# A change to a kernel

A Trainium2 kernel in Tile. Each change is traced through the code before it is run; then its result is given, and at the end why.

## The inputs

From the reference program:

~~~python
kernel_name = 'mk_conv_seq_d2_conv_nchw128_68a323'
~~~

The reference program's inputs, by name, type and shape:

~~~text
x: float32 [4, 128, 128, 128]
L0_conv_ln1_g: float32 [128]
L0_conv_ln1_b: float32 [128]
L0_conv_w_qkv: float32 [128, 384]
L0_conv_w_out: float32 [128, 128]
L0_conv_b_out: float32 [128]
L0_conv_ln2_g: float32 [128]
L0_conv_ln2_b: float32 [128]
L0_conv_w_p0: float32 [128, 256]
L0_conv_b_p0: float32 [256]
L0_conv_dw_k: float32 [256, 1, 5, 5]
L0_conv_bn_g: float32 [256]
L0_conv_bn_b: float32 [256]
L0_conv_w_p2: float32 [256, 128]
L0_conv_b_p2: float32 [128]
L1_conv_w1: float32 [128, 128, 3, 3]
L1_conv_w2: float32 [128, 128, 3, 3]
L1_conv_gamma1: float32 [128]
L1_conv_beta1: float32 [128]
L1_conv_gamma2: float32 [128]
L1_conv_beta2: float32 [128]
~~~

## The kernel

This version passes the check below. Parts that the changes do not touch are left out, as marked.

~~~python
from contextlib import ExitStack, nullcontext
import concourse.bass as bass
import concourse.tile as tile
from concourse import bass_isa, mybir
from concourse.masks import make_identity
from concourse._compat import with_exitstack
F32 = mybir.dt.float32
F8 = mybir.dt.float8e4
AF = mybir.ActivationFunctionType
ALU = mybir.AluOpType
AX = mybir.AxisListType
P = 128
HEADS = 4
HD = P // HEADS
RS = 16
STEP = RS - 2
NR = (P - RS) // STEP + 1
NT = RS * RS
RB = 4
LB = 8
NBLK = P // RB
NU2 = NBLK // 2
QW = P + 2
LN_EPS = 1e-5
BN_EPS = 1e-5
ROUND = 12582912.0
N_TAPS = 25
MAX_SCORE = 64.0
GR = 16
CW = P // 2
KD = 2 * (GR + 4)
NCK = 8
NG = P // GR + 1
UW = 4 * NG * CW - CW
MANUAL = {mybir.EngineType.PE, mybir.EngineType.Activation, mybir.EngineType.DVE, mybir.EngineType.SP}
def row_chunks(start, stop, n=RB):
    return [(r, min(n, stop - r)) for r in range(start, stop, n)]
# ... lines 38 to 65 left out
):
    nc = tc.nc
    B = x.shape[0]
    PSUM = bass.MemoryType.PSUM
    tag = "s" if safe else "f"
    const = ctx.enter_context(tc.tile_pool(name=f"const_{tag}", bufs=1))
    dram = ctx.enter_context(
        tc.tile_pool(name=f"dram_{tag}", bufs=1, space=bass.MemoryType.DRAM)
    )
    xf_d = [dram.tile([P, P * P], F32, name=f"xf_d{b}") for b in range(B)]
    y2_d = [dram.tile([2 * GR, 2 * P, NG, CW], F32, name=f"y2_d{b}") for b in range(B - 1)]
    y2_d.append(dram.tile([P + 4, 2, 2 * P, CW], F32, name=f"y2_d{B - 1}"))
    cv_d = [dram.tile([P // GR, 2 * P, GR * P], F32, name=f"cv_d{b}") for b in range(B)]
    dw_d = dram.tile([2 * NCK, KD, 3, 16 * 32], F32, name="dw_d")
    pad_d = dram.tile([2 * GR + 3, 7, 2 * P], F32, name="pad_d")
    band_d = dram.tile([32, 3, KD, 2 * P], F32, name="band_d")
    c1_d = [dram.tile([P, P * P], F32, name=f"c1_d{b}") for b in range(B - 1)]
    id_d = [dram.tile([P, P * P], F32, name=f"id_d{b}") for b in range(B)]
    vectors, used = const.tile([P, 25], F32, name="vectors"), [0]
    def vector(v, name):
        n = v.shape[0] // P
        t = vectors[:, used[0] : used[0] + n]
        used[0] += n
        nc.sync.dma_start(out=t, in_=v.rearrange("(h p) -> p h", p=P))
        return t
    nc.scalar.preload_act_table_set("natural_log_exp_and_others")
    ident = const.tile([P, P], F32, name="ident")
    make_identity(nc, ident)
    ones = const.tile([P, HD], F32, name="ones")
# ... lines 95 to 98 left out
    wqkv = const.tile([P, 3 * P], F32, name="wqkv")
    nc.sync.dma_start(out=wqkv, in_=w_qkv)
    g1, b1 = vector(ln1_g, "g1"), vector(ln1_b, "b1")
    wo = const.tile([P, P], F32, name="wo")
    nc.sync.dma_start(out=wo, in_=w_out)
    bo = vector(b_out, "bo")
    g2, b2 = vector(ln2_g, "g2"), vector(ln2_b, "b2")
    wp0 = const.tile([P, 2, P], F32, name="wp0")
    nc.sync.dma_start(out=wp0, in_=w_p0.rearrange("p (h m) -> p h m", h=2))
    bp0 = vector(b_p0, "bp0")
    with (
        tc.tile_pool(name=f"prep_{tag}", bufs=1) as prep,
        tc.tile_pool(name=f"ps_p_{tag}", bufs=1, space=PSUM) as ps_p,
    ):
        center = prep.tile([P, P], F32, name="center")
        nc.vector.tensor_scalar(center, ident, -1.0 / P, None, ALU.add)
        nc.vector.tensor_scalar(wqkv[:, :P], wqkv[:, :P], float(HD) ** -0.5, None, ALU.mult)
        pb = ps_p.tile([P, 8], F32, name="pb")
        nc.tensor.matmul(pb[:, 0:1], wqkv[:, :P], b1, start=True, stop=True)
        nc.vector.tensor_copy(qb, pb[:, 0:1])
        bv = prep.tile([P, 1], F32, name="bv")
# ... lines 120 to 128 left out
        for w in (wqkv, wp0.rearrange("p h m -> p (h m)")):
            n = w.shape[1]
            pw = ps_p.tile([P, 3 * P], F32, name="pw")
# ... lines 132 to 137 left out
    stp = sctx.enter_context(tc.tile_pool(name=f"st0_{tag}", bufs=1))
    st0 = stp.tile([P, NCK, 2, 4, len(units), 6], F32, name="st0")
    mvp = stp.tile([P, 2, NCK * 2 * 4], F32, name="mvp")
    def chunk_stats(k):
        flat = st0[:, k].rearrange("p a j n s -> p (a j) (n s)")
        for m in range(8):
            nc.vector.bn_aggr(mvp[:, :, 8 * k + m], flat[:, m, :])
    with ExitStack() as actx:
        pool = lambda name, bufs, **k: actx.enter_context(
            tc.tile_pool(name=f"{name}_{tag}", bufs=bufs, **k)
# ... lines 148 to 152 left out
        small = pool("small", 6)
        up, cp = pool("up", 3), pool("cp", 3)
        ps_s, ps_o, ps_m = (pool(n, k, space=PSUM) for n, k in (("ps_s", 1), ("ps_o", 1), ("ps_m", 3)))
        bctx = actx.enter_context(ExitStack())
        pool = lambda name, bufs: bctx.enter_context(tc.tile_pool(name=f"{name}_{tag}", bufs=bufs))
        xp, yp, sums = pool("xp", 2), pool("yp", 2), pool("sums", 1)
        att, attn_t, attn_v = pool("att", 2 if safe else 4), pool("attn_t", 2), pool("attn_v", 2)
        y2t = [[y2p.tile([P, RB, 2, CW], F32, name=f"y2_{h}{n}") for n in range(2)] for h in range(2)]
        stores = []
        xb, xr, yr, qs, kr, ob = {}, {}, {}, {}, {}, {}
        def scratch(n):
            return up.tile([P, UW], F32, name="u")[:, :n]
        def band_matrices():
            held = {}
            def zeros():
                zero = scratch(28 * CW)
                nc.gpsimd.memset(zero, 0.0)
                held["taps"] = taps = scratch(2 * P)[:N_TAPS]
                nc.sync.dma_start(out=taps, in_=dw_k.rearrange("c o i j -> (o i j) c"))
                n = (2 * GR + 3) * 7 * 2 * P // P
                nc.sync.dma_start(
                    out=pad_d.rearrange("y x c -> (y x c)").rearrange("(p n) -> p n", p=P),
                    in_=zero[:, :n],
                )
                held["zero"] = zero
            def edge(b, m, n, g):
                if b == B - 1:
                    d = y2_d[b][P + 2 :] if g else y2_d[b][0:2]
                    out = d.rearrange("r e c x -> (r e c x)").rearrange("(p n x) -> p n x", p=P, x=CW)
                else:
                    out = bass.AP(
                        y2_d[b].tensor, y2_d[b][m, 0, g, 0:1].offset,
                        [[n * NG * CW, P], [NG * CW, n], [1, CW]],
                    )
                nc.sync.dma_start(
                    out=out, in_=held["zero"][:, : n * CW].rearrange("p (n x) -> p n x", x=CW)
                )
            def padded_taps():
                for dy in range(5):
                    nc.sync.dma_start(
                        out=pad_d[GR - 1 + dy, 1:6, :], in_=held["taps"][5 * dy : 5 * dy + 5, :]
                    )
            def by_outputs(ro):
                for eo in range(2):
                    nc.sync.dma_start(
                        out=band_d[2 * ro + eo].rearrange("s (r e) c -> s r (e c)", e=2),
                        in_=bass.AP(
                            pad_d.tensor,
                            pad_d[GR - 1 - ro, 1 - eo, 0:1].offset,
                            [[4 * P, 3], [7 * 2 * P, GR + 4], [1, 4 * P]],
                        ),
                    )
            def load(c, s):
                by_m = scratch(32 * 64)[:KD].rearrange("p (m c) -> p m c", m=32)
                nc.sync.dma_start(
                    out=by_m, in_=band_d[:, s, :, c : c + 64].rearrange("m p c -> p m c")
                )
                held[c, s] = by_m
# ... lines 211 to 224 left out
            def several(*steps):
                def run_all():
                    for s in steps:
                        s()
                return run_all
# ... lines 230 to 243 left out
        def quantised(n, w):
            q = const.tile([P, 9, P], F8, name=f"wq{n}")
            ks = const.tile([P, 1], F32, name=f"kscale{n}")
            wq.append(q)
            kscale.append(ks)
            held = {}
            def load():
                held["w"] = scratch(9 * P)
                nc.sync.dma_start(out=held["w"], in_=w)
            def largest():
                am = small.tile([P, 1], F32, name="am", bufs=2)
                nc.vector.tensor_reduce(am, held["w"], AX.X, ALU.max, apply_absolute_value=True)
                held["row"] = row = rowp.tile([4, 256], F32, name="row")
                store(row[0:1, :P].rearrange("a p -> p a"), am)
            def spread():
                row = held["row"]
                held["am"] = dev.tile([P, 256], F32, name="rstd")[:, :P]
                nc.sync.dma_start(out=held["am"], in_=bass.AP(row.tensor, row.offset, [[0, P], [1, P]]))
            def scales():
                alpha = held["alpha"] = small.tile([P, 1], F32, name="alpha", bufs=2)
                nc.vector.tensor_reduce(alpha, held["am"], AX.X, ALU.max)
                nc.vector.tensor_scalar(alpha, alpha, 1e-12, None, ALU.add)
                nc.vector.tensor_scalar(ks, alpha, 1.0 / 105.0, None, ALU.mult)
                held["ra"] = small.tile([P, 1], F32, name="ra", bufs=2)
                nc.vector.reciprocal(held["ra"], alpha)
            def clip():
                nc.vector.tensor_scalar(held["w"], held["w"], held["ra"], 1.0, ALU.mult, ALU.min)
            def widen():
                nc.vector.tensor_scalar(held["w"], held["w"], -1.0, 7.0, ALU.max, ALU.mult)
            def to_int():
                nc.vector.tensor_scalar(held["w"], held["w"], ROUND, None, ALU.add)
            def to_f8():
                nc.vector.tensor_scalar(
                    q.rearrange("p t o -> p (t o)"), held["w"], ROUND, None, ALU.subtract, saturate=False
                )
            def clip_all():
                scales()
                clip()
            return [load, largest, spread, clip_all, widen, to_int, to_f8]
        def selector(room):
            sel = room[:, : 4 * P].rearrange("p (q m) -> p q m", m=P)
            firsts = ident[:, 0:P:32]
            nc.vector.tensor_copy(
                sel, bass.AP(firsts.tensor, firsts.offset, [firsts.ap[0], firsts.ap[1], [0, P]])
            )
            return sel
        def normalise(src, n, sel=None):
            held = {}
            w = n // 4
            def squares():
                held["sq"] = sq = work.tile([P, LB * P], F32, name="sq")
                nc.scalar.activation(sq[:, :n], src(), AF.Square)
            def variance():
                ps = ps_m.tile([P, 2, 256], F32, name="pm")
# ... lines 298 to 303 left out
                held["rstd"] = rstd = dev.tile([P, 256], F32, name="rstd")
# ... lines 305 to 310 left out
            def deviation():
                rstd = held.pop("rstd")[:, :w]
                nc.scalar.activation(rstd, rstd, AF.Ln, bias=eps_t)
                nc.scalar.activation(rstd, rstd, AF.Exp, scale=-0.5)
                if sel is not None:
                    held["rstd"] = rstd
                    return
                held["row"] = row = rowp.tile([4, 256], F32, name="row")
                nc.scalar.dma_start(out=row[:, :w], in_=rstd[0:P:32, :])
            def spread():
                if sel is not None:
                    rstd = held.pop("rstd")
                    held["all"] = [ps_m.tile([P, 2, n // 4], F32, name="pm") for _ in range(2)]
# ... lines 324 to 327 left out
                    held["xn"] = xnp.tile([P, LB * P], F32, name="xn")
                    return
                row = held.pop("row")
                held["xn"] = xn = xnp.tile([P, LB * P], F32, name="xn")
# ... lines 332 to 335 left out
            def scaled():
                xn = held.pop("xn")
                halves = [xn[:, hh * n // 2 : (hh + 1) * n // 2] for hh in range(2)]
                for hh, t in enumerate(halves):
                    by = held["all"][hh].rearrange("p q w -> p (q w)") if sel is not None else t
                    nc.vector.tensor_tensor(t, by, src()[:, hh * n // 2 : (hh + 1) * n // 2], ALU.mult)
                return halves
            return squares, variance, deviation, spread, scaled
        def store(out, in_):
            stores.append((out, in_))
        def flush(n, engine=nc.sync):
            for out, in_ in stores[:n]:
                engine.dma_start(out=out, in_=in_)
            del stores[:n]
        def product(out, w, v):
            for q in range(4):
                m = slice(32 * q, 32 * q + 32)
                nc.tensor.matmul(out[m], w[:, m], v, start=True, stop=True)
        def rows_of(t, r, n):
            return t[:, r : r + n, :].rearrange("p r c -> p (r c)")
        def windows(a, n):
            a = a[:, : n * P]
            return bass.AP(a.tensor, a.offset, [a.ap[0], [STEP, NR], [P, n], [1, RS]])
        def load_rows(pool, name, t, r, n):
            b, i = bands[t]
            xt = pool.tile([P, LB * P], F32, name=name)
            nc.sync.dma_start(
                out=xt[:, : n * P].rearrange("p (r c) -> p r c", c=P),
                in_=x[b, :, i * STEP + r : i * STEP + r + n, :],
            )
            return xt
        def row_blocks(t):
            return row_chunks(0 if bands[t][1] == 0 else 2, RS, LB)
        def load_ahead(t, n):
            if t + 1 < len(bands):
                nxt = row_blocks(t + 1)[n]
                xb[t + 1, nxt[0]] = load_rows(xp, "xt", t + 1, *nxt)
        def ln1_begin(t):
            b, i = bands[t]
            qs[t] = yp.tile([P, RS, P], F32, name="q")
            if i:
                nc.gpsimd.tensor_copy(rows_of(qs[t], 0, 2), rows_of(qs[t - 1], RS - 2, 2))
            for held, name in ((yr, "yr"), (kr, "kr")):
                held[t] = yp.tile([P, NR, RS, RS], F32, name=name)
                if i:
                    nc.gpsimd.tensor_copy(
                        held[t][:, :, 0:2, :], held[t - 1][:, :, RS - 2 :, :]
                    )
        def ln1_chunks(t, sel=None):
            chunks = []
            for at, (r, n) in enumerate(row_blocks(t)):
# ... lines 387 to 390 left out
                def second(r=r, n=n, at=at, held=held, scaled=scaled):
                    held["xn"] = scaled()
                    load_ahead(t, at)
                    for hh in range(2):
                        nc.gpsimd.tensor_copy(
                            yr[t][:, :, r + hh * n // 2 : r + (hh + 1) * n // 2, :],
                            windows(held["xn"][hh], n // 2),
                        )
                def project(m, hh, r=r, n=n // 2, held=held):
                    r = r + hh * n
                    pm = ps_m.tile([P, 512], F32, name="pm")
                    product(pm[:, : n * P], wqkv[:, m * P : (m + 1) * P], held["xn"][hh])
                    if m:
                        nc.scalar.copy(kr[t][:, :, r : r + n, :], windows(pm, n))
                    else:
                        nc.scalar.activation(
                            rows_of(qs[t], r, n), pm[:, : n * P], AF.Identity, bias=qb
                        )
# ... lines 409 to 413 left out
        def post_begin(t):
            b, i = bands[t]
            rows = RS if i == NR - 1 else STEP
            o = ob[t]
            if i:
                nc.gpsimd.tensor_tensor(o[:, 0:2, :], o[:, 0:2, :], ob[t - 1][:, RS - 2 :, :], ALU.add)
                nc.gpsimd.tensor_scalar(o[:, 0:2, :], o[:, 0:2, :], 0.5, 1.0, ALU.mult, ALU.mult)
            seam = o[:, :rows, STEP : STEP * NR].rearrange("p r (j c) -> p r j c", c=STEP)[:, :, :, 0:2]
            nc.gpsimd.tensor_scalar(seam, seam, 0.5, 1.0, ALU.mult, ALU.mult)
        def finished(t):
            return row_chunks(0, RS if bands[t][1] == NR - 1 else STEP, LB)
        def fetch(t, n):
            xr[t, n] = load_rows(rp, "xr", t, *finished(t)[n])
        def post_chunks(t, sel=None):
            b, i = bands[t]
            chunks = []
            for at, (r, n) in enumerate(finished(t)):
# ... lines 431 to 434 left out
                def project(hh, r=r, n=n, at=at, held=held):
                    if hh == 0:
                        held["xf"] = xfp.tile([P, LB * P], F32, name="xf")
                    px = slice(hh * n // 2 * P, (hh + 1) * n // 2 * P)
                    pm = ps_m.tile([P, 512], F32, name="pm")
# ... lines 440 to 449 left out
                def second(held=held, scaled=scaled):
                    held["xn"] = scaled()
                def p0(h, hh, r=r, n=n // 2, held=held):
                    row = i * STEP + r + hh * n
                    pm = ps_m.tile([P, 512], F32, name="pm")
# ... lines 455 to 484 left out
            return chunks
        def weights(wt, k, jj, n, dma):
            for half in range(2):
                dma(
                    out=wt[64 * half : 64 * half + KD].rearrange("p s c m -> p s (c m)"),
                    in_=dw_d[2 * k + half, :, :, 256 * jj : 256 * (jj + n)],
                )
        def depthwise(outs, wt, ut, n):
            for j in range(n // 4):
                for s, (a, z) in ((1, (0, CW)), (0, (1, CW)), (2, (0, CW - 1))):
                    for half in range(2):
                        hs = slice(64 * half, 64 * half + KD)
                        for q in range(4):
                            c = 4 * j + q
                            nc.tensor.matmul(
                                outs[half][32 * q : 32 * q + 32, j, :, a:z],
                                wt[hs, s, c, :], ut[hs, :, c, a + s - 1 : z + s - 1],
                                start=(s == 1), stop=(s == 2),
                            )
        def input_of(b, g, ng, ch, n, a, z):
            return bass.AP(
                y2_d[b].tensor,
                y2_d[b][GR * g + a, 0, ch, 0:1].offset,
                [[2 * P * CW, 2 * (z - a)], [GR * 2 * 2 * P * CW, ng], [1, n * CW]],
            )
        def conv_steps(n, ahead=2):
# ... lines 511 to 515 left out
            def load(at):
                k, jj, c = tiles[at]
                if c == 0:
                    W[k, jj] = up.tile([P, 3, 8, 32], F32, name="w")
                    weights(W[k, jj], k, jj, 1, nc.sync.dma_start)
                if b < B - 1:
                    t = scratch(UW)
                    U[at] = bass.AP(t.tensor, t.offset, [t.ap[0], [CW, ng], [NG * CW, nc_], [1, CW]])
                    for a, z in ((0, GR), (GR, GR + 4)):
                        for half, engine in enumerate((nc.sync, nc.scalar)):
                            src = y2_d[b][0, 32 * k + 16 * half + 8 * jj + c, 0, 0:1].offset
                            engine.dma_start(
                                out=t[64 * half + 2 * a : 64 * half + 2 * z],
                                in_=bass.AP(
                                    y2_d[b].tensor, src + (CW if a else 0),
                                    [[2 * P * NG * CW, 2 * (z - a)], [1, UW]],
                                ),
                            )
                    return
                ut = scratch(ng * nc_ * CW)
                U[at] = ut = ut.rearrange("p (g c x) -> p g c x", g=ng, c=nc_)
                for half in range(2):
                    ch = 32 * k + 16 * half + 8 * jj + c
                    for a, z in ((0, GR), (GR, GR + 4)):
                        nc.sync.dma_start(
                            out=ut[64 * half + 2 * a : 64 * half + 2 * z].rearrange(
                                "p g c x -> p g (c x)"
                            ),
                            in_=input_of(b, g0, ng, ch, nc_, a, z),
                        )
            def products(at):
                k, jj, c0 = tiles[at]
                ut, wt = U.pop(at), W[k, jj]
                if tail:
                    pc = score_banks(at, ng)
                else:
                    pc = [ps_m.tile([P, nj, ng, CW], F32, name="pm") for _ in range(2)]
                depthwise(pc, wt[:, :, c0:], ut, nc_)
                return pc
            def results(at, pc):
                k, jj, c0 = tiles[at]
                for half in range(2):
                    cv = cp.tile([P, nj, ng, CW], F32, name="c")
                    nc.scalar.copy(
                        cv.rearrange("p j g x -> p (j g x)"), pc[half].rearrange("p j g x -> p (j g x)")
                    )
                    for j in range(nj):
                        nc.vector.bn_stats(
                            st0[:, k, half, 2 * jj + c0 // 4 + j, n, :], cv[:, j].rearrange("p g x -> p (g x)")
                        )
                        ch = 32 * k + 16 * half + 8 * jj + c0 + 4 * j
                        store(
                            bass.AP(
                                cv_d[b].tensor,
                                cv_d[b][g0, ch, 0:1].offset,
                                [[CW, P], [2 * P * GR * P, ng], [1, CW]],
                            ),
                            cv[:, j],
                        )
            def begin():
                for at in range(ahead):
                    load(at)
            steps.append(begin)
            for at in range(len(tiles)):
                def one(at=at):
                    if at + ahead < len(tiles):
                        load(at + ahead)
                    while pending:
                        pending.pop(0)()
                    pc = products(at)
                    if tail:
                        pending.append(lambda: results(at, pc))
                    else:
                        results(at, pc)
                steps.append(one)
            return steps
        def score_banks(at, ng):
            sc = ps_s.tile([P, 2, 2, NT], F32, name=f"sc{at % 2}")
            return [
                sc[:, half].rearrange("p a n -> p (a n)").rearrange("p (j g x) -> p j g x", g=ng, x=CW)
                for half in range(2)
            ]
        def conv_rest(n, pool):
            b, g0, ng = units[n]
            tiles = [(k, jj) for k in range(NCK) for jj in range(2)]
            ahead = 6
            U, W = {}, {}
            def load(at, a, z, g, m):
                k, jj = tiles[at]
                for half, engine in enumerate((nc.sync, nc.gpsimd)):
                    engine.dma_start(
                        out=U[at][64 * half + 2 * a : 64 * half + 2 * z, g : g + m].rearrange(
                            "p g c x -> p g (c x)"
                        ),
                        in_=input_of(b, g0 + g, m, 32 * k + 16 * half + 8 * jj, 8, a, z),
                    )
            def begin(at):
                U[at] = pool.tile([P, ng, 8, CW], F32, name="ur", bufs=ahead)
                W[at] = pool.tile([P, 3, 8, 32], F32, name="wr", bufs=ahead)
                weights(W[at], *tiles[at], 1, nc.gpsimd.dma_start)
            for at in range(ahead):
                begin(at)
                load(at, 0, GR, 0, ng - 1)
                load(at, GR, GR + 4, 0, ng - 2)
            def step(at):
                k, jj = tiles[at]
                pc = score_banks(at, ng)
                depthwise(pc, W[at], U[at], 8)
                for half in range(2):
                    cv = cp.tile([P, 2, ng, CW], F32, name="c")
                    nc.scalar.copy(
                        cv.rearrange("p j g x -> p (j g x)"), pc[half].rearrange("p j g x -> p (j g x)")
                    )
                    for j in range(2):
                        nc.vector.bn_stats(
                            st0[:, k, half, 2 * jj + j, n, :], cv[:, j].rearrange("p g x -> p (g x)")
                        )
                        (nc.sync, nc.scalar)[half].dma_start(
                            out=bass.AP(
                                cv_d[b].tensor,
                                cv_d[b][g0, 32 * k + 16 * half + 8 * jj + 4 * j, 0:1].offset,
                                [[CW, P], [2 * P * GR * P, ng], [1, CW]],
                            ),
                            in_=cv[:, j],
                        )
            def run_all():
                for at in range(ahead):
                    load(at, 0, GR, ng - 1, 1)
                    load(at, GR, GR + 4, ng - 2, 2)
                for at in range(len(tiles)):
                    step(at)
                    if at % 2:
                        chunk_stats(at // 2)
                    if at + ahead < len(tiles):
                        begin(at + ahead)
                        load(at + ahead, 0, GR, 0, ng)
                        load(at + ahead, GR, GR + 4, 0, ng)
            return run_all
        def attention(t):
            b, i = bands[t]
            S = {}
            def begin():
                ob[t] = op.tile([P, RS, P], F32, name="ob")
            def queries(j, hs, r=0, n=RS):
                return qs[t][hs, r : r + n, j * STEP : j * STEP + RS]
            def region(src, j):
                return src[t][:, j].rearrange("p r c -> p (r c)")
            def values_in(j):
                two = range(j, min(j + 2, NR))
                pv = ps_m.tile([P, 2, 2, P], F32, name="pm")
                for m in range(len(two)):
                    for c in range(2):
                        product(
                            pv[:, m, c, :], region(yr, j + m)[:, c * P : (c + 1) * P], wqkv[:, 2 * P :]
                        )
                v = attn_v.tile([P, 2, 2, P], F32, name="v")
                nc.scalar.copy(v[:, : len(two)], pv[:, : len(two)])
                for m in range(len(two)):
                    S["v", j + m] = v[:, m]
            def scores(j):
                sc = [ps_s.tile([P, 2, 2, NT], F32, name=f"sc{p}") for p in range(2)]
# ... lines 677 to 685 left out
                for p in range(2):
                    pt = att.tile([P, 2, 2, NT], F32, name="pt")
                    nc.scalar.activation(pt, sc[p], AF.Exp)
                    S["pt", j].append(pt)
            def halves(j):
                S["sm", j] = []
                for p in range(2):
                    sm = sums.tile([P, 2, NT], F32, name=f"sm{p}")
                    pt = S["pt", j][p]
                    add = nc.vector.tensor_tensor if p else nc.gpsimd.tensor_tensor
                    add(sm, pt[:, :, 0, :], pt[:, :, 1, :], ALU.add)
                    S["sm", j].append(sm)
            def scores_safe(j):
                S["pt", j] = [att.tile([P, 2, 2, NT], F32, name="pt") for p in range(2)]
                qt = attn_t.tile([P, NT], F32, name="rd")
# ... lines 701 to 703 left out
                for h in range(HEADS):
                    hs = slice(h * HD, (h + 1) * HD)
                    sc = ps_s.tile([P, 2, 2, NT], F32, name=f"sc{h % 2}")
# ... lines 707 to 712 left out
                    nmax = small.tile([P, 2], F32, name="nmax")
                    nc.vector.tensor_reduce(nmax, sc[:, 0], AX.X, ALU.max, negate=True)
                    pr = attn_t.tile([P, 2, NT], F32, name="pr")
                    den = small.tile([P, 2], F32, name="den")
# ... lines 717 to 732 left out
            def values(j):
                pt, v = S.pop(("pt", j)), S.pop(("v", j))
                po = ps_o.tile([P, 2, NT], F32, name="po")
# ... lines 736 to 742 left out
                if not safe:
                    sm = S.pop(("sm", j))
                    for h in range(HEADS):
                        hs = slice(h * HD, (h + 1) * HD)
                        nc.tensor.matmul(
                            po[hs, 1, :], ones, sm[h // 2][:, h % 2, :], start=True, stop=True
                        )
                o, po_ = ob[t], po[:, 0, :].rearrange("p (r c) -> p r c", c=RS)
                new = o[:, :, j * STEP + 2 if j else 0 : j * STEP + RS]
                part = attn_t.tile([P, RS, 2], F32, name="part")
# ... lines 753 to 756 left out
                else:
                    rd = sums.tile([P, NT], F32, name="rd")
# ... lines 759 to 763 left out
                if j:
                    seam = o[:, :, j * STEP : j * STEP + 2]
                    nc.gpsimd.tensor_tensor(seam, seam, part, ALU.add)
            begin()
            if safe:
                return scores_safe, lambda j: None, values_in, values
            return scores, halves, values_in, values
        def beside(t, sel=None):
            one = list(early) if t else ln1_chunks(1)
            early[:] = ln1_chunks(t + 2) if t + 2 < T else []
            two = post_chunks(t - 1, sel) if t else []
            had = len(todo)
            if t >= 2:
                b, i = bands[t - 2]
                if i == NR - 1 and b < B - 1:
                    todo.extend(conv_steps(b))
                    share[0] = NR if b < B - 2 else 5
                elif b == B - 1 and i == 4:
                    todo.extend(conv_steps(B - 1))
                    share[0] = 7
            fresh = len(todo) > had
            n = len(todo) // share[0] if fresh else -(-len(todo) // max(share[0], 1))
            conv = [todo.pop(0) for _ in range(n if t < T else 0)]
            share[0] -= 1
            a1, a2 = one if one else ([None] * 9,) * 2
            b1, b2 = two if two else ([None] * 11,) * 2
            if t == T:
                more = lambda n: [todo.pop(0) for _ in range(min(n, len(todo)))]
                return [
                    *more(2), *b1[:2], *b2[:2], b1[2], *more(1), b1[3], b2[2], *more(1), b2[3], b1[4], b2[4],
                    *more(1), b1[5], b2[5], *more(1), b1[6], *b1[7:], b2[6], *more(1), *b2[7:], *more(len(todo)),
                ]
            c = [[] for _ in range(NR)]
            order = (1, 5, 7, 3, 8, 4, 6, 2, 0) if fresh else (1, 5, 3, 7, 8, 4, 6, 2, 0)
            for j in sorted(order[: len(conv)]):
                c[j] = [conv.pop(0)]
            x1 = lambda: fetch(t, 0)
            x2 = lambda: fetch(t, 1)
            f, left[:] = list(left), b2[7:]
            s1 = early[0][0] if early else None
            plan = [
                ([a1[1]], [], f, [*c[0], a1[2]]),
                ([], [a1[3], *c[1]], [], [a2[0]]),
                ([a2[1]], [a1[4]], b1[:2], [*c[2], a2[2]]),
                ([], [a2[3], *c[3]], [], [b1[2]]),
                ([b1[3]], [a2[4]], [*a1[5:], *b2[:2]], [*c[4], b1[4]]),
                ([], [b1[5], *c[5]], [], [b2[2]]),
                ([b2[3]], [b1[6]], a2[5:], [*c[6], b2[4]]),
                ([], [b2[5], x1, *c[7]], [], []),
                ([], [b2[6], x2], b1[7:], [*c[8], s1]),
            ]
            if t == 0:
                plan[0] = ([], [], [], [*c[0], *a1[:3]])
            if t <= NR:
                left[:] = [*b1[9:], *b2[7:]]
                full = (f[:3], f[3:], b1[:2], b2[:2], a1[5:7], a1[7:], a2[5:7], a2[7:], b1[7:9])
                plan = [(one, two, w, four) for (one, two, three, four), w in zip(plan, full)]
            return plan
        def run(steps):
            for s in steps:
                if s:
                    n = len(stores)
                    s()
                    flush(n)
        T = len(bands)
        todo, share, left, early, tail, pending = [], [0], [], [], [], []
        wq, kscale = [], []
        one, two = quantised(0, w1), quantised(1, w2)
        for n in range(len(one) + 1):
            todo += one[n : n + 1] + two[max(n - 1, 0) : n]
        todo += band_matrices()
        share[0] = NR + 1
        for blk in row_blocks(0):
            xb[0, blk[0]] = load_rows(xp, "xt", 0, *blk)
        bng, bnb = vector(bn_g, "bng"), vector(bn_b, "bnb")
        wp2 = const.tile([P, 2, P], F32, name="wp2")
        nc.sync.dma_start(out=wp2, in_=w_p2.rearrange("(h p) m -> p h m", p=P))
        bp2 = vector(b_p2, "bp2")
        ga1, be1 = vector(gamma1, "ga1"), vector(beta1, "be1")
        ga2, be2 = vector(gamma2, "ga2"), vector(beta2, "be2")
        with nullcontext() if safe else tc.manual_schedule(engines=MANUAL):
            ln1_begin(0)
            sel = selector(scratch(4 * P))
            for steps in zip(*ln1_chunks(0, sel)):
                run(steps)
            last = None
            for t in range(T):
                flush(len(stores))
                scores, halves, values_in, values = attention(t)
                if t + 1 < T:
                    ln1_begin(t + 1)
                for j, side in enumerate(beside(t)):
                    scores(j)
                    if last:
                        last()
                    run(side[0])
                    halves(j)
                    if j == 0 and t:
                        post_begin(t - 1)
                    run(side[1])
                    if j % 2 == 0:
                        values_in(j)
                    run(side[2])
                    run(side[3])
                    last = lambda j=j, values=values: values(j)
            last()
            flush(len(stores))
            post_begin(T - 1)
            bctx.close()
            late = actx.enter_context(tc.tile_pool(name=f"late_{tag}", bufs=1))
            tail.append(True)
            run(left)
            left.clear()
            flush(len(stores))
            rest = conv_rest(len(units) - 1, late)
            run(beside(T, selector(late.tile([P, 4 * P], F32, name="sel"))))
            run(pending)
            flush(len(stores))
            rest()
    def affine(mean, var, n, gamma, beta, name):
        rs = const.tile([P, n], F32, name=f"rs{name}")
        nc.vector.tensor_scalar(rs, var, BN_EPS, None, ALU.add)
        nc.gpsimd.tensor_tensor(rs, rs, mhalf[:, :n], ALU.pow)
        scale = const.tile([P, n], F32, name=f"scale{name}")
        nc.vector.tensor_tensor(scale, rs, gamma, ALU.mult)
        shift = const.tile([P, n], F32, name=f"shift{name}")
        nc.vector.tensor_tensor(shift, mean, scale, ALU.mult)
        nc.vector.tensor_tensor(shift, beta, shift, ALU.subtract)
        return scale, shift
    def batchnorm(st, gamma, beta, ks, times, name):
        mv = const.tile([P, 2], F32, name=f"mv{name}")
        ks2 = const.tile([P, 1], F32, name=f"ks2{name}")
        gk = const.tile([P, 2], F32, name=f"gk{name}")
        bt = const.tile([P, 1], F32, name=f"bt{name}")
        at = B * NBLK - 8
        def before():
            nc.vector.tensor_tensor(ks2, ks, ks, ALU.mult)
            for n, sign in enumerate((1.0, -1.0)):
                nc.vector.tensor_scalar(gk[:, n : n + 1], gamma, ks, sign * times, ALU.mult, ALU.mult)
            nc.vector.tensor_scalar(bt, beta, times, None, ALU.mult)
        def most():
            nc.vector.bn_aggr(mv, st[:, :at, :].rearrange("p c s -> p (c s)"))
            half = at * RB * P / 2.0
            for n in range(2):
                e = st[:, at - 1, 3 * n : 3 * n + 3]
                nc.vector.memset(e[:, 0:1], half)
                nc.vector.tensor_copy(e[:, 1:2], mv[:, 0:1])
                nc.vector.tensor_scalar(e[:, 2:3], mv[:, 1:2], half, None, ALU.mult)
        def rest():
            nc.vector.bn_aggr(mv, st[:, at - 1 :, :].rearrange("p c s -> p (c s)"))
            rs = const.tile([P, 1], F32, name=f"rs{name}")
            nc.vector.tensor_scalar(rs, mv[:, 1:2], ks2, BN_EPS, ALU.mult, ALU.add)
            nc.gpsimd.tensor_tensor(rs, rs, mhalf[:, :1], ALU.pow)
            scale = const.tile([P, 2], F32, name=f"scale{name}")
            nc.vector.tensor_scalar(scale, gk, rs, None, ALU.mult)
            shift = const.tile([P, 1], F32, name=f"shift{name}")
            nc.vector.scalar_tensor_tensor(
                shift, mv[:, 0:1], scale[:, 1:2], bt, ALU.mult, ALU.add
            )
            return scale[:, 0:1], shift
        return before, most, rest
    mv0 = const.tile([P, 2, 2], F32, name="mv0")
    with (
        nullcontext() if safe else tc.manual_schedule(engines=MANUAL),
        tc.tile_pool(name=f"bn0_{tag}", bufs=1) as bn0,
        tc.tile_pool(name=f"ps_q_{tag}", bufs=1, space=PSUM) as ps_q,
    ):
        nk = NCK * 2 * 4
        mv = mvp
        sq = bn0.tile([P, nk], F32, name="sqp")
        nc.vector.tensor_tensor(sq, mv[:, 0, :], mv[:, 0, :], ALU.mult)
        nc.vector.tensor_tensor(mv[:, 1, :], mv[:, 1, :], sq, ALU.add)
        all1 = bn0.tile([P, 1], F32, name="all1")
        nc.vector.memset(all1, 1.0 / 32)
        pq = ps_q.tile([P, 2, 2], F32, name="pq")
        ex = bn0.tile([P, 2, nk, 4], F32, name="ex")
# ... lines 940 to 954 left out
        sq0 = bn0.tile([P, 2], F32, name="sq0")
# ... lines 956 to 959 left out
    if not safe:
        with (
            tc.tile_pool(name="prep2", bufs=1) as prep,
            tc.tile_pool(name="ps_p2", bufs=1, space=PSUM) as ps_p,
        ):
            sq = prep.tile([P, 2 * P], F32, name="sq")
            nc.vector.tensor_tensor(sq, wqkv[:, : 2 * P], wqkv[:, : 2 * P], ALU.mult)
            all1 = prep.tile([P, P], F32, name="all1")
            nc.vector.memset(all1, 1.0)
            pn = ps_p.tile([P, 2 * P], F32, name="pn")
            nc.tensor.matmul(pn, all1, sq, start=True, stop=True)
            norm = prep.tile([P, 2 * HEADS], F32, name="norm")
# ... lines 972 to 974 left out
            mask = prep.tile([P, HEADS], F32, name="mask")
# ... lines 976 to 978 left out
            qb2 = prep.tile([P, 1], F32, name="qb2")
            nc.vector.tensor_tensor(qb2, qb, qb, ALU.mult)
            nc.vector.tensor_scalar(mask, mask, qb2, None, ALU.mult)
            pq = ps_p.tile([P, HEADS], F32, name="pq")
            nc.tensor.matmul(pq, all1, mask, start=True, stop=True)
            bound = prep.tile([P, HEADS], F32, name="bound")
# ... lines 985 to 987 left out
            top = prep.tile([P, 1], F32, name="top")
# ... lines 989 to 992 left out
    st1 = const.tile([P, B * NBLK, 6], F32, name="st1")
    st2 = const.tile([P, B * NBLK, 6], F32, name="st2")
    q1p = ctx.enter_context(tc.tile_pool(name="q1p", bufs=1))
    def padded(pool, name):
        q = pool.tile([P, QW, QW], F8, name=name)
        nc.gpsimd.memset(q[:, 0, :], 0.0)
        nc.gpsimd.memset(q[:, QW - 1, :], 0.0)
        nc.gpsimd.memset(q[:, 1 : QW - 1, 0:1], 0.0)
        nc.gpsimd.memset(q[:, 1 : QW - 1, QW - 1 :], 0.0)
        return q
    U = 2 * RB * P
    units = [(b, k) for b in range(B) for k in range(NU2)]
    def pixels(k):
        return slice(k * U, (k + 1) * U)
    def rows_in(q, k):
        return q[:, 1 + 2 * RB * k : 1 + 2 * RB * (k + 1), 1 : 1 + P]
    def conv3x3(pool, n, w):
        b, k = units[n]
        pc = pool.tile([P, 2, RB, P], F32, name="pc")
        for h in range(2):
            r = (2 * k + h) * RB
            for t in range(9):
                dy, dx = divmod(t, 3)
                nc.tensor.matmul(
                    pc[:, h], w[:, t, :], q1[b][:, r + dy : r + dy + RB, dx : dx + P],
                    start=(t == 0), stop=(t == 8),
                )
        return pc.rearrange("p h r c -> p h (r c)")
    def stats_of(st, n, pc):
        for h in range(2):
            nc.vector.bn_stats(st[:, 2 * n + h, :], pc[:, h])
    def to_int(q, a):
        nc.vector.tensor_scalar(
            q, a.rearrange("p (r c) -> p r c", c=P), ROUND, None, ALU.subtract, saturate=False
        )
    c1_s = q1p.tile([P, P * P], F32, name="c1_s")
# ... lines 1029 to 1031 left out
    def gelu_stage():
        with (
            tc.tile_pool(name="ld", bufs=3) as ld,
            tc.tile_pool(name="bw", bufs=2) as bw,
            tc.tile_pool(name="ps_b", bufs=2, space=PSUM) as ps_b,
            tc.tile_pool(name="ps_c", bufs=2, space=PSUM) as ps_c,
        ):
            loaded, stores = {}, []
            def load(n):
                b, k = units[n]
                cv = ld.tile([P, 2, U], F32, name="cv")
                nc.sync.dma_start(
                    out=cv,
                    in_=cv_d[b][k // 2].rearrange("(h p) n -> p h n", p=P)[:, :, pixels(k % 2)],
                )
                loaded[n] = [cv]
            def load_xf(n):
                b, k = units[n]
                xf = ld.tile([P, U], F32, name="xfl")
                nc.sync.dma_start(out=xf, in_=xf_d[b][:, pixels(k)])
                loaded[n].append(xf)
            def gelus(n):
                for px in (slice(0, U // 2), slice(U // 2, U)) if n == 0 else (slice(0, U),):
                    cv = loaded[n][0][:, :, px]
                    for h in range(2):
                        nc.scalar.activation(
                            cv[:, h], cv[:, h], AF.Gelu, bias=sh0[:, h : h + 1], scale=sc0[:, h : h + 1]
                        )
                    nc.scalar.activation(cv, cv, AF.Gelu)
            def second_projection(n):
                b, k = units[n]
                cv, xf = loaded.pop(n)
                pb = ps_b.tile([P, 2, RB * P], F32, name="pb")
# ... lines 1065 to 1070 left out
                y = bw.tile([P, U], F32, name="y")
# ... lines 1072 to 1077 left out
                a = bw.tile([P, U], F32, name="a")
# ... lines 1079 to 1081 left out
            def quantise(n, a):
                b, k = units[n]
                nc.vector.tensor_scalar(a, a, 15.0, ROUND, ALU.mult, ALU.add)
                to_int(rows_in(q1[b], k), a)
            def keep(n, pc):
                b, k = units[n]
                c = c1_s[:, pixels(k)] if b == B - 1 else bw.tile([P, U], F32, name="c1")
                nc.scalar.copy(c, pc.rearrange("p h n -> p (h n)"))
                if b < B - 1:
                    stores.append((c1_d[b][:, pixels(k)], c))
# ... lines 1092 to 1119 left out
    def last_stages():
        with (
            tc.tile_pool(name="fp", bufs=3) as fp,
            tc.tile_pool(name="zp", bufs=4) as zp,
            tc.tile_pool(name="idp", bufs=8) as idp,
            tc.tile_pool(name="ps_d", bufs=4, space=PSUM) as ps_d,
        ):
# ... lines 1127 to 1131 left out
            def load_first(n):
                b, k = units[n]
                if b == B - 1:
                    firsts[n] = c1_s[:, pixels(k)]
                else:
                    firsts[n] = fp.tile([P, U], F32, name="c1l")
                    nc.sync.dma_start(out=firsts[n], in_=c1_d[b][:, pixels(k)])
            def load_id(at):
                b, k = units[order[at]]
                idt[at] = idp.tile([P, U], F32, name="idt")
                nc.sync.dma_start(out=idt[at], in_=id_d[b][:, pixels(k)])
# ... lines 1143 to 1172 left out
            for at, n in enumerate(order):
                b, k = units[n]
                pc = conv3x3(ps_d, n, wq[1]).rearrange("p h n -> p (h n)") if b < B - 1 else c1_s[:, pixels(k)]
                z = zp.tile([P, U], F32, name="z")
# ... lines 1177 to 1186 left out
def conv_seq_kernel(tc: tile.TileContext, *args: bass.AP):
    nc = tc.nc
    with tc.tile_pool(name="flag", bufs=1) as fp:
        flag = fp.tile([1, 1], mybir.dt.int32, name="flag")
        layers(tc, False, flag, *args)
        large = nc.values_load(flag[0:1, 0:1])
        with tc.If(large > 0):
            layers(tc, True, flag, *args)
_INS = [
# ... lines 1196 to 1200 left out
def kernel(**inputs):
# ... lines 1202 to 1208 left out
    for name in _INS:
# ... lines 1210 to 1215 left out
        args.append(nc.dram_tensor(f"in_{name}_dram", a.shape, _mybir.dt.from_np(a.dtype), kind="ExternalInput").ap())
    args.append(nc.dram_tensor("out_0_dram", tuple(inputs["x"].shape), _mybir.dt.float32, kind="ExternalOutput").ap())
# ... lines 1218 to 1222 left out
~~~

## The check

Each version is built for the chip and then run in the instruction-level simulator with its race detector on. The run must end, and the outputs must be finite and agree with the reference within bounds. A version can fail by a data race, a semaphore race, a deadlock, NaN or inf, wrong values, a read of memory that it has not written, or a refusal by the build. The simulator fills memory that was never written with NaN and refuses most reads of bytes that still belong to an earlier tile. Tile gives a tile its slot at its first write; tiles of one tag take their slots in the order in which the code first writes them, while other ready work may be reordered; a deadlock over slots is found when the kernel is built. The race detector takes semaphore waits and drains, with what follows from them, as order. Queue order serves between TensorE's matmuls and transposes, except in the row-tile case below; on another engine it does not order a compute instruction's write after an earlier compute instruction's read, whatever the distance. It also counts as data races, when nothing orders them, two engines on one PSUM bank and 32-partition quadrant, reads included; two matmuls from different row tiles of one tiling mode into one bank and quadrant; and two Pool instructions in which different Q7 cores both read or both write the same 16 partitions, the cores being counted from each operand's start partition. A wait on an engine's compute instruction covers its earlier compute instructions. Most reads of SBUF or PSUM bytes last written under another tensor's name are refused, padding included.

## Change 1, to the kernel above

~~~diff
--- before.py
+++ after.py
@@ -184,7 +184,7 @@
                         y2_d[b].tensor, y2_d[b][m, 0, g, 0:1].offset,
                         [[n * NG * CW, P], [NG * CW, n], [1, CW]],
                     )
-                nc.sync.dma_start(
+                nc.gpsimd.dma_start(
                     out=out, in_=held["zero"][:, : n * CW].rearrange("p (n x) -> p n x", x=CW)
                 )
             def padded_taps():
@@ -546,14 +546,8 @@
             def products(at):
                 k, jj, c0 = tiles[at]
                 ut, wt = U.pop(at), W[k, jj]
-                if tail:
-                    pc = score_banks(at, ng)
-                else:
-                    pc = [ps_m.tile([P, nj, ng, CW], F32, name="pm") for _ in range(2)]
+                pc = [ps_m.tile([P, nj, ng, CW], F32, name="pm") for _ in range(2)]
                 depthwise(pc, wt[:, :, c0:], ut, nc_)
-                return pc
-            def results(at, pc):
-                k, jj, c0 = tiles[at]
                 for half in range(2):
                     cv = cp.tile([P, nj, ng, CW], F32, name="c")
                     nc.scalar.copy(
@@ -580,13 +574,7 @@
                 def one(at=at):
                     if at + ahead < len(tiles):
                         load(at + ahead)
-                    while pending:
-                        pending.pop(0)()
-                    pc = products(at)
-                    if tail:
-                        pending.append(lambda: results(at, pc))
-                    else:
-                        results(at, pc)
+                    products(at)
                 steps.append(one)
             return steps
         def score_banks(at, ng):
@@ -622,7 +610,7 @@
                 pc = score_banks(at, ng)
                 depthwise(pc, W[at], U[at], 8)
                 for half in range(2):
-                    cv = cp.tile([P, 2, ng, CW], F32, name="c")
+                    cv = pool.tile([P, 2, ng, CW], F32, name="cr", bufs=8)
                     nc.scalar.copy(
                         cv.rearrange("p j g x -> p (j g x)"), pc[half].rearrange("p j g x -> p (j g x)")
                     )
@@ -777,21 +765,21 @@
                 b, i = bands[t - 2]
                 if i == NR - 1 and b < B - 1:
                     todo.extend(conv_steps(b))
-                    share[0] = NR if b < B - 2 else 5
+                    share[0] = NR
                 elif b == B - 1 and i == 4:
                     todo.extend(conv_steps(B - 1))
-                    share[0] = 7
             fresh = len(todo) > had
             n = len(todo) // share[0] if fresh else -(-len(todo) // max(share[0], 1))
-            conv = [todo.pop(0) for _ in range(n if t < T else 0)]
+            if T > t > T - NR:
+                n = -(-(len(todo) + (17 if t < T - 3 else 0)) // (T - t))
+            conv = [todo.pop(0) for _ in range(n)]
             share[0] -= 1
             a1, a2 = one if one else ([None] * 9,) * 2
             b1, b2 = two if two else ([None] * 11,) * 2
             if t == T:
-                more = lambda n: [todo.pop(0) for _ in range(min(n, len(todo)))]
                 return [
-                    *more(2), *b1[:2], *b2[:2], b1[2], *more(1), b1[3], b2[2], *more(1), b2[3], b1[4], b2[4],
-                    *more(1), b1[5], b2[5], *more(1), b1[6], *b1[7:], b2[6], *more(1), *b2[7:], *more(len(todo)),
+                    *b1[:2], *b2[:2], b1[2], b1[3], b2[2], b2[3], b1[4], b2[4],
+                    b1[5], b2[5], b1[6], *b1[7:], b2[6], *b2[7:],
                 ]
             c = [[] for _ in range(NR)]
             order = (1, 5, 7, 3, 8, 4, 6, 2, 0) if fresh else (1, 5, 3, 7, 8, 4, 6, 2, 0)
@@ -826,7 +814,7 @@
                     s()
                     flush(n)
         T = len(bands)
-        todo, share, left, early, tail, pending = [], [0], [], [], [], []
+        todo, share, left, early = [], [0], [], []
         wq, kscale = [], []
         one, two = quantised(0, w1), quantised(1, w2)
         for n in range(len(one) + 1):
@@ -871,14 +859,12 @@
             post_begin(T - 1)
             bctx.close()
             late = actx.enter_context(tc.tile_pool(name=f"late_{tag}", bufs=1))
-            tail.append(True)
+            assert not todo
             run(left)
             left.clear()
             flush(len(stores))
             rest = conv_rest(len(units) - 1, late)
             run(beside(T, selector(late.tile([P, 4 * P], F32, name="sel"))))
-            run(pending)
-            flush(len(stores))
             rest()
     def affine(mean, var, n, gamma, beta, name):
         rs = const.tile([P, n], F32, name=f"rs{name}")
~~~

### Trace

1. Hunks in order.
   - `edge`: the padding DMA from `held["zero"]` into `y2_d` moves from the SP queue to the Pool queue.
   - `products`: always uses two `pm` tiles of `ps_m`, and copies, takes statistics and stores inline. `results` disappears.
   - `one`: the `pending` draining goes.
   - `conv_rest.step`: `cv` moves from `cp`, tag `c`, to `late`, tag `cr`, with 8 slots.
   - `beside`: `share` is no longer set to 5 or 7, a new count applies for `T > t > T - NR`, and the list for t == T loses its `more(...)` entries.
   - Tail: `tail` and `pending` go, `assert not todo` comes in, and `run(pending)` with `flush(len(stores))` goes.

2. `edge` on Pool. The source is `zero`, an SBUF tile in a `u` slot, filled by `nc.gpsimd.memset(zero, 0.0)`. The destination is DRAM with the same dtype, so there is no transpose and no PSUM. The Trainium skill's DMA page lets GpSimd issue plain copies.
   Can the DMA read before the memset lands? `MANUAL` omits Pool, so Tile may reorder it, but the tracked read-after-write on `zero` yields a semaphore wait, and readers of `y2_d` wait likewise. Can it hold a `u` slot for ever? The DMA depends only on the memset and on earlier accesses to its DRAM tile, so the slot frees without any later SP work. The calls to `edge` are in left-out lines. `zero` has 28 * 64 columns, so n is at most 28: 128 * 28 = 3584 runs, about 224 per engine, with no narrow fan-out. Closed.

3. Count the steps. NR = (128 - 16) // 14 + 1 = 9 and NG = 9. The setup of `tiles` is left out. The printed shapes give 4 channels per tile for an early image (UW = 4*9*64 - 64) and a `pm` tile of one bank, which fits 32 tiles plus `begin`, 33 steps. For the last image, 8 channels fit 16 tiles plus `begin`, 17 steps, agreeing with the new constant 17.

4. Does the early `todo` empty in time? `share[0] = NR + 1` = 10 at t = 0, falling to 1 at t = 9, where the ceiling takes all that is left. A middle image enters at share 9: 33 // 9 = 3, then 4, 4, 4, 4, 4, 4, 3, 3, which totals 33.

5. Last image. At t = T-8, with the B-2 steps fresh: (33+17)/8 gives 7, leaving 26. T-7: 43/7 gives 7, leaving 19. T-6: 36/6 = 6, leaving 13. T-5: 30/5 = 6, leaving 7. T-4: 24/4 = 6, leaving 1. At T-3, 17 more arrive: 18/3 = 6. T-2: 12/2 = 6. T-1: 6/1 = 6, leaving 0.
   Are steps dropped because `order` has only 9 entries? The maximum is 7. Does `len(todo) // share[0]` divide by zero at T-3? `share` was 9 at T-8 and loses one per band, so it is 4. At t = T, `fresh` is false and the ceiling of 0 gives n = 0. `assert not todo` holds on these counts.

6. Are the inputs ready when the last image's steps start? At T-3 `order[:6]` sorts to 1, 3, 4, 5, 7, 8: the leftover step runs at j = 1 and `begin` at j = 3. Unit rows 0 to 63 need input rows to 65. Bands up to i = 4 complete 70 rows, their last `f` runs at j = 0, and following steps flush their stores. `begin` is later than the old j = 1, so it reads nothing sooner itself. For image B-2, `begin` stays at j = 1 as its first fresh slot.

7. `products` inline. `pm` has three slots; two are written by PE, then each is copied by ACT. The next writer of the same `pm` slot waits on that copy's release. `pc[half]` is one bank: 1*8*64 or 2*4*64 = 512 fp32. No second engine enters a bank unsynchronised, since Tile tracks by bank. The `u` and `w` rings have three slots; with `ahead` = 2, load at+2 takes the `u` slot of at-1, and any `w` slot it takes is that of at-1 or older; their products precede it. Closed.

8. Space for `cr`: 8 * 2048 = 16384 bytes. `late` totals 6*8192 + 6*3072 + 2048 + 16384 = 86016. It takes the place of `bctx`, fast version: xp 8192; yp 2*(8192+9216+9216) = 53248; sums 5120; att 16384; attn_t at least 256; attn_v 4096; in all 87296. It fits with 1280 to spare.
   The safe version has `att` at 2 and no `sm` tiles, so its printed `bctx` is about 8192+53248+8192+6400+4096 = 80128, less than 86016. Is that an overflow? The pools below are nearly the same as in the fast version, which had to hold 87296 above them. The safe extras `nmax` and `den` in `small` add at most some hundreds of bytes, so 86016 still lies under a level already reached. Closed.

9. `cr` ordering. ACT writes it, DVE reads `cv[:, j]`, and SP or ACT issues the DMA. The ninth tile waits for the readers of whichever earlier one held its slot, all issued earlier. The whole tile is written before any read. `chunk_stats(at // 2)` still follows steps 2k and 2k+1.

10. The t == T list. `b1` appears as [:2], 2, 3, 4, 5, 6, [7:], and `b2` likewise, so all eleven entries of each run. `pending` and `tail` have no printed use left.

11. The removed `flush(len(stores))`. `run` takes `n = len(stores)` before `s()`, so a store queued by the very last step stays queued. Conv results no longer run here, so their need for this flush is gone. Does the last `b2` step queue one? That would leave `y2_d` rows unwritten before `run_all` loads groups ng-1 and ng-2. The body of `p0` (455 to 484) is left out. `flush(n, engine=nc.sync)` has an engine parameter that no printed call uses, so a hidden line may issue stores itself. The printed lines show neither, and the risk stays open without a proven fault.

12. Conv stores of T-1 are emitted by `last(); flush(len(stores))`, and those of `left` by the flush after it, both kept.

13. Weighing: counts, slots, space and ordering close on printed lines. The riskiest new allocation is `cr`, closed by the 87296 bytes released at `bctx.close()`. The open item is the dropped flush, which would leave unwritten DRAM to be read if the last `p0` queues its store. The forecast is that the version passes.

Verdict before the run: it passes the check (chance of passing: 70 in 100).

### Result

The version produced NaN or inf.

~~~text
NonfiniteError: y2_d3_71 has 2048 nan elements, 3.125%
~~~

## Trying a fix

Step 11 names it: nothing flushes a store queued by the last `b2` step. In `y2_d3`, 65536 is `load`'s 32 * 4 * 512; 2048 is padded rows 126 and 127, 2 * 2 * 8 * 64. Channels 128 up first load at tile 8, likely lacking the last `p0`'s store.

~~~diff
--- before.py
+++ after.py
@@ -866,4 +866,5 @@
             rest = conv_rest(len(units) - 1, late)
             run(beside(T, selector(late.tile([P, 4 * P], F32, name="sel"))))
+            flush(len(stores))
             rest()
     def affine(mean, var, n, gamma, beta, name):
~~~

The restored flush issues the last queued store before `rest()` traces its loads, so Tile sees the write first and makes the loads wait. It adds no tile, no slot and no convolution step. The build and the run up to the load of tile 8, six tiles ahead of its products, already came through; what remains is the later `cr` tiles and the final stages, which the NaN may have hidden. Their orders are tracked, so a second fault is unlikely. Chance of passing: 90 in 100.

The patched version passed the check.

The run confirms the cause: with the flush back, every store queued in the t == T list is issued before `rest()`, and the output passes; the patched version was not run on a chip. The store call of the last `p0` lies in left-out lines. That a store was still queued there follows from the run, because `flush` does nothing on an empty list. The patch cures the fault. It takes back one removed line, the flush; `pending`, `tail` and `results` stay gone. The other printed `run` loops keep a flush after them, so no second place needs mending.

## Why change 1 failed

The rule comes from the code: `store` only appends to `stores`, and `run` counts `n = len(stores)` before `s()`, so its `flush(n)` leaves out what the final step queues. In the new t == T list that final step is the last of `b2[7:]`. Before the change the list ended in `*more(len(todo))`. Taking 17 steps for the last image, as the trace does, nine were left at t == T and two of them came after `b2[7:]`, so `run` issued the store after the first of these two; the `flush(len(stores))` after `run(pending)` would have issued it in any case. The change removed both, and no printed line issues the store now. A chip would be harmed too (not run): the convolution would read whatever that DRAM held.

The trace in hindsight. Step 11 found the place and then let it go: it asked whether the last `b2` step queues a store and suggested that a hidden line might issue stores itself.

Step 10 counted the entries of the list rightly, but did not ask which entry now comes last.

Printed lines point to the answer. After `last()` comes `flush(len(stores))`, which empties the list; then `run(left)`, whose steps are `b2[7:]`, is followed by another `flush(len(stores))`. `run` itself issues what all steps but the final one queue, so that second flush issues anything only if the final `b2` step queues a store. This is a strong hint and not a proof, since a flush may also stand there as a precaution. Step 12 said as much, "those of `left` by the flush after it", without carrying it back to the t == T list, which ends in the same `*b2[7:]`.

The counts of steps 4 and 5 and the byte sums of step 8 hold on recount. Step 13 forecast a pass over an open item on which the output depended; the patched version needed that item alone.

To carry over. When a change removes a flush of a deferred list, or the later steps that used to drain it, find which step now runs last before the reader. If that step queues a store and nothing issues it before the reader, the reader misses it. Where the body of the step is not at hand, a flush after the same kind of step elsewhere in the code is a hint that it queues one.
